# Two-layer graph network: max-pooled, then mean-aggregated, over edges in destination order

A Trainium2 kernel in raw Bass, and a series of changes to it. Each change is traced through the code, then its result is given.

Edges lie over 128 partitions with 1563 steps each, and the kernel scans them twice: phase 0 keeps a running maximum per destination node, phase 1 a running sum. At every step the Scalar engine multiplies a source row by its edge weight into PSUM, the Vector engine combines it with the previous step in S, and the Sync engine stores S to DRAM in blocks of 16 steps. Source rows come from three places: Pool gathers into G, rows of x gathered early into XR and projected on chip, and one-hot products of "quads" whose codes are loaded into SE. The buffers U and CP are shared by tenants whose lives follow each other. Semaphores such as s_mul, s_cmb, s_sst, s_sp and s_si order the engines, and each engine works through its own queue in order.

## The inputs

The reference program's inputs, by name, type and shape:

~~~text
x: float32 [12500, 128]
src: int32 [200000]
dst: int32 [200000]
edge_attr_128: float32 [200000, 128]
edge_weight: float32 [200000]
L0_gnn_W_pool: float32 [128, 128]
L0_gnn_b_pool: float32 [128]
L0_gnn_W1_self: float32 [128, 128]
L0_gnn_W1_neigh: float32 [128, 128]
L0_gnn_b1: float32 [128]
L0_gnn_W2_self: float32 [128, 128]
L0_gnn_W2_neigh: float32 [128, 128]
L0_gnn_b2: float32 [128]
~~~

## The kernel

This version passes the check below. Parts that the changes do not touch are left out, as marked.

~~~python
from contextlib import ExitStack
import concourse.bass as bass
from concourse import mybir
P = 128
D = 128
N = 12500
E = 200000
NT = 98
NP = NT * P
TS = 1563
EP = TS * P
T = 16
NB = (TS + T - 1) // T
GT = 4
NGR = (NT + GT - 1) // GT
NG = 16
NX = 16
NS = 3
RW = D + 1
NRS = 3
K = 88
LOADS = [1, 1, 2, 4, 5, 6, 6]
NGX = NGR + K // GT
XAT = {128 + 6 * i: i for i in range(K)}
SEQ = [t for t in range(TS) if t not in XAT]
NJ = NT // 2
SPL = 40
SPL1 = 160
Q1 = [(0, 568 + 64 * i, 64) for i in range(15)]
Q2 = [(1, SPL + 59 * i, 59) for i in range(25)]
QUADS = Q1 + Q2
QN = len(QUADS)
K1 = len(Q1) * NJ
NHOT = 4
def quad_steps(u):
    phase, t, n = QUADS[u]
    t = (t + n + 25) // 4 * 4
    while t % 16 == 8 or phase == 0 and any(t + i in XAT for i in range(4)):
        t += 4
    return range(t, t + 4)
def quad_mul(u):
    return QUADS[u][0] * TS + quad_steps(u)[-1] + 1
PICKS = {(phase, t + j * n // NJ): [] for phase, t, n in QUADS for j in range(NJ)}
for u, (phase, t, n) in enumerate(QUADS):
    for j in range(NJ):
        PICKS[phase, t + j * n // NJ].append((u, j))
SOURCES = {(phase, max(t // T - 3, 0)): u for u, (phase, t, n) in enumerate(QUADS)}
TAKEN = {(phase, t + n + 7): u for u, (phase, t, n) in enumerate(QUADS)}
READ = {(phase, t + n + 11): u for u, (phase, t, n) in enumerate(QUADS)}
SPLIT = [(g, k) for r in range(0, NGR, 2) for k in range(3) for g in range(r, min(r + 2, NGR))]
SPLIT_STEPS = [{n: SPL1 + 4 * n for n in range(len(SPLIT))}, {n: n // 2 for n in range(len(SPLIT))}]
SPLIT_PLACES = [{t: [n for n in places if places[n] == t] for t in places.values()} for places in SPLIT_STEPS]
assert max(SPLIT_PLACES[1]) < SPL
SCALAR_LAG = 6
PAT = {(QUADS[u][0], t): (u, i) for u in range(QN) for i, t in enumerate(quad_steps(u))}
GORD = [(0, t) for t in SEQ if (0, t) not in PAT] + [(1, t) for t in range(TS) if (1, t) not in PAT]
SLOT = {pt: n for n, pt in enumerate(GORD)}
AT = {t: n for n, t in enumerate(SEQ)}
H0 = 3
HE = 92
HS = 34
def slot_of(phase, t):
    return SLOT.get((phase, t))
def column(t):
    return XAT[t] if t in XAT else K + AT[t]
NEG = -1.0e38
TINY = 1e-12
ALU = mybir.AluOpType
ACT = mybir.ActivationFunctionType
# ... lines 70 to 72 left out
TWO = 0x40000000
U8 = mybir.dt.uint8
def tiles_of(g):
    if g >= NGR:
        return range(NGR * GT + (g - NGR) * GT, NGR * GT + (g - NGR + 1) * GT)
    return range(g * GT, min(g * GT + GT, NT))
def steps_of(b):
    return range(b * T, min(b * T + T, TS))
def hist_of(b):
    early = 2 * (HS - H0)
    if b < HS:
        return [k for k in (2 * (b - H0), 2 * (b - H0) + 1) if k >= 0]
    return [k for k in range(early, NB) if HS + (k - early) * (HE - HS) // (NB - early) == b]
AHEAD = 16
OWN_FIRST, OWN_EACH = 120, 57
OWN = {OWN_FIRST + OWN_EACH * g: g for g in range(NGR + 1)}
assert max(OWN) + AHEAD < TS and OWN_FIRST > len(SPLIT) + AHEAD
def own_groups(b):
    return [g for g in range(3 * b, 3 * b + 3) if 0 <= g < NGR]
def own_load_block(g):
    return (OWN_FIRST + OWN_EACH * g - AHEAD) // T - 2
def own_store_block(g):
    return (OWN_FIRST + OWN_EACH * (g + 1)) // T + 1
def build(nc, x, src, srcq, dstx, ew, w_pool, b_pool, w1s, w1n, b1, w2s, w2n, b2, out):
    feat = nc.dram_tensor("feat_tab", (NP, D), F32).ap()
    htab = nc.dram_tensor("h_tab", (NP, D), F32).ap()
    scan1 = nc.dram_tensor("scan1", (EP, RW), F32).ap()
    scan2 = nc.dram_tensor("scan2", (EP, D), F32).ap()
    own1tab = nc.dram_tensor("own1_tab", (NP, D), F32).ap()
    owntab = nc.dram_tensor("own_tab", (NP, D), F32).ap()
    codes = nc.dram_tensor("codes", (QN, 8 * P), BF16).ap()
    with ExitStack() as ctx:
        def sb(name, shape, dt=F32):
            return ctx.enter_context(nc.sbuf_tensor(name, shape, dt))
        def ps(name, shape, dt=F32):
            return ctx.enter_context(nc.psum_tensor(name, shape, dt))
        def sem(name):
            return ctx.enter_context(nc.semaphore(name))
        A = sb("A", [P, NT, D])
        AB = A[:, :, :].rearrange("p n d -> p (n d)").bitcast(BF16).rearrange("p (n k d) -> p n k d", k=2, d=D)
        G = sb("G", [P, NG, D])
        S = sb("S", [P, NS, T, RW])
        S2 = S[:, :, :, :].rearrange("p n t d -> p n (t d)")[:, :, 0:T * D].rearrange("p n (t d) -> p n t d", d=D)
        SR = (S, S2)
        TMP = S[:, NS - 1, :, :].rearrange("p t d -> p (t d)")[:, 0:TS]
        SRC = sb("SRC", [P, TS], I32)
        nh, nl = T * NT, T * P
        CP = sb("CP", [P, nh + nl])
        CUR = CP[:, 0:TS].bitcast(I32)
        PRV = CP[:, nh:nh + TS].bitcast(I32)
        HI = CP[:, 0:nh].bitcast(BF16).rearrange("p (k n t) -> p k n t", k=4, t=8)
        LO = CP[:, nh:nh + nl].bitcast(BF16).rearrange("p (k n t) -> p k n t", k=4, t=8)
        EW = sb("EW", [P, TS])
        M = sb("M", [P, TS])
        C = sb("C", [P, TS])
        WS = sb("WS", [P, TS])
        HL = sb("HL", [P, TS + 1])
        HB = HL[:, :].bitcast(BF16)[:, 0:TS]
        LB = HL[:, :].bitcast(BF16)[:, TS + 1:2 * TS + 1]
        U = sb("U", [P, K * D])
        XR = U[:, :].rearrange("p (k d) -> p k d", d=D)
        LO1 = U[:, 0:NT * P // 2].bitcast(BF16).rearrange("p (n d) -> p n d", d=D)
        PB = (U[:, NT * P // 2:NT * P // 2 + 28 * P], CP[:, 0:28 * P])
        SE = [v[:, 0:8 * P].rearrange("p (k n) -> p k n", k=2) for v in PB]
        HOT = [v[:, 8 * P:24 * P].bitcast(BF16).rearrange("p (k n) -> p k n", k=NHOT) for v in PB]
        ROWS = [v[:, 24 * P:28 * P] for v in PB]
        at = [0]
        def part(*shape):
            n = 1
            for k in shape:
                n *= k
            at[0] += n
            assert at[0] <= K * D
            v = U[:, at[0] - n:at[0]]
            return v.rearrange("p (a b c) -> p a b c", b=shape[1], c=shape[2])
        NR = part(NRS, GT, RW)
        NTT = part(2, GT, P)
        RST = part(3, GT, D)
        X = part(3, GT, D)
        LU = (K * D - at[0]) // (GT * P // 2) * GT
        LOU = U[:, at[0]:at[0] + LU * P // 2].bitcast(BF16).rearrange("p (n d) -> p n d", d=D)
        LOH = HL[:, 0:(NT - LU) * P // 2].bitcast(BF16).rearrange("p (n d) -> p n d", d=D)
        BB = sb("BB", [P, D])
# ... lines 156 to 158 left out
        QX = first[:, 0:8 * P]
        QB = first[:, 8 * P:12 * P].bitcast(BF16)
        F = sb("F", [P, 3, GT, D])
        FR = sb("FR", [P, RW])
        CX = sb("CX", [P, P + 1])
        W = sb("W", [P, 5, D])
        BO = [sb(f"BO{i}", [P, D]) for i in range(2)]
# ... lines 166 to 181 left out
        iot = scr[:, :].bitcast(I32)
        eps5 = sb("eps5", [P, 1])
        neg = sb("neg", [P, 1])
        st6 = sb("st6", [P, 2, GT, 6])
# ... lines 186 to 225 left out
        s_fst = [sem(f"s_fst{i}") for i in range(3)]
        s_v = sem("s_v")
        s_dg = sem("s_dg")
        s_bc = sem("s_bc")
        s_q = sem("s_q")
        s_g = [sem(f"s_g{i}") for i in range(NG)]
        s_xg = [sem(f"s_xg{i}") for i in range(NX)]
        s_mul = sem("s_mul")
        s_cmb = sem("s_cmb")
        s_wc = sem("s_wc")
        s_ws = sem("s_ws")
# ... lines 237 to 241 left out
        s_hist = sem("s_hist")
        s_hc = sem("s_hc")
        s_cum = sem("s_cum")
        s_e = sem("s_e")
# ... lines 246 to 250 left out
        s_fg = sem("s_fg")
        s_ff = sem("s_ff")
        s_fs = sem("s_fs")
        s_n = [sem(f"s_n{i}") for i in range(NRS * GT)]
        s_sc = sem("s_sc")
        s_mt = sem("s_mt")
        s_nt = sem("s_nt")
        s_mm = sem("s_mm")
        s_rst = sem("s_rst")
        s_ssq = sem("s_ssq")
        s_nsq = sem("s_nsq")
        s_rn = sem("s_rn")
        s_hn = sem("s_hn")
        s_hst = [sem(f"s_hst{i}") for i in range(3)]
        s_qt = sem("s_qt")
        s_qh = sem("s_qh")
        s_qp = sem("s_qp")
        s_qc = sem("s_qc")
        s_x2 = [sem(f"s_xx{i}") for i in range(3)]
# ... lines 270 to 283 left out
        def rows(tab, g):
            n = len(tiles_of(g))
            return tab[g * GT * P:(g * GT + n) * P, :].rearrange("(j p) d -> p j d", p=P)
        def uses(slot, n, of):
            return len(range(slot, of, n))
        def all_done(eng, sems, of, times=1):
            for i, s in enumerate(sems):
                eng.wait_ge(s, 16 * uses(i, len(sems), of) * times)
        def arrived(eng, sems, i, of=0, times=1):
            n = len(sems)
            eng.wait_ge(sems[i % n], 16 * (times * uses(i % n, n, of) + i // n + 1))
        iota2 = pC[:, :].bitcast(BF16).rearrange("p (n t) -> p n t", t=8)
        def bank(g):
            return g % 2 if g < NGR else 0
        def low_tile(phase, j):
            if phase == 0:
                return LO1[:, j, :]
            return LOU[:, j, :] if j < LU else LOH[:, j - LU, :]
        def third(phase, g, k):
            r = tiles_of(g)
            a, c = r[0], r[-1] + 1
            if k < 2:
                return AB[:, a:c, k, :]
            if phase == 0:
                return LO1[:, a:c, :]
            return LOU[:, a:c, :] if c <= LU else LOH[:, a - LU:c - LU, :]
        def split_done(eng, phase, g, k):
            before = phase * 3 * len(range(g % 2, NGR, 2))
            eng.wait_ge(s_sd[g % 2], before + 3 * (g // 2) + k + 1)
        def scaled(t):
            return (pT, pM)[t // 4 % 2][1][:, t % 4, :]
        def picked(u):
            second = (pR[0], pC)[QUADS[u][0]]
            return (pM[0][:, :, :].rearrange("p a b -> p (a b)"), second[:, :])[u % 2]
        def sources(phase):
            return (pR[1], pH)[phase][:, :]
        def raw(g):
            if g >= NGR:
                return XR[:, (g - NGR) * GT:(g - NGR + 1) * GT, :]
            return A[:, g * GT:g * GT + len(tiles_of(g)), :]
        def in_quad(bank, n):
            return bank[:, 0:n * P].rearrange("p (k n) -> p k n", k=n)
        def turned(g):
            return F[:, g % 3, :, :] if g >= NGR else raw(g)
        def projected(g):
            return raw(g) if g >= NGR else F[:, g % 3, 0:len(tiles_of(g)), :]
        def raw_arrived(eng, g):
            if g >= NGR:
                for i in range((g - NGR) * GT, (g - NGR + 1) * GT):
                    arrived(eng, s_xg, i)
            else:
                eng.wait_ge(s_x[max(i for i in range(len(LOADS)) if sum(LOADS[:i]) <= g)], 16)
        block = ctx.enter_context(nc.Block())
        @block.sync
        def _(sp):
            def load_x(g):
                sp.dma_start(X[:, g % 3, 0:len(tiles_of(g)), :], rows(x, g)).then_inc(s_x2[g % 3], 16)
            sp.dma_start(SRC[:, 0:K], src[:, 0:K]).then_inc(s_srcx, 16)
            g = 0
            for i, n in enumerate(LOADS):
# ... lines 344 to 349 left out
                if i == 3:
                    sp.dma_start(SRC[:, K:TS], src[:, K:TS]).then_inc(s_src, 16)
                    sp.dma_start(CUR[:, :], dstx[1:EP + 1].rearrange("(p t) -> p t", p=P)).then_inc(s_dst, 16)
                    sp.dma_start(PRV[:, :], dstx[0:EP].rearrange("(p t) -> p t", p=P)).then_inc(s_dst, 16)
                    sp.dma_start(EW[:, :], ew.rearrange("(p t) -> p t", p=P)).then_inc(s_ew, 16)
                    sp.dma_start(QX[0:QN, 4 * P:8 * P].bitcast(I32), srcq).then_inc(s_qi, 16)
            for i, b in enumerate((b1, b2)):
                sp.dma_start(BO[i][:, :], b.rearrange("(a d) -> a d", a=1).to_broadcast([P, D])).then_inc(s_b, 16)
            for i, w in enumerate((w1s, w1n, w2s, w2n)):
                sp.dma_start(W[:, i + 1, :], w).then_inc(s_b, 16)
            for g in range(NGR):
# ... lines 361 to 364 left out
            def store_blocks(phase):
# ... lines 366 to 368 left out
                for b in range(NB):
                    r = steps_of(b)
                    if (phase, b) in SOURCES:
                        load_sources(SOURCES[phase, b])
                    if phase == 0:
                        for g in own_groups(b - 3):
# ... lines 375 to 377 left out
                    if phase:
                        for g in range(NGR):
                            if b == own_load_block(g):
                                load_nodes(g)
                            if b == own_store_block(g):
                                store_own(g)
                    sp.wait_ge(s_cmb, phase * TS + r[-1] + 1)
                    if phase == 0:
                        sp.wait_ge(s_wc, b + 1)
                    sp.dma_start(tab[:, r[0]:r[-1] + 1, :], SR[phase][:, b % NS, 0:len(r), 0:w])\
                        .then_inc(s_sst[b % NS], 16)
            def load_nodes(g):
                if g >= 3:
                    sp.wait_ge(s_qt, g - 2)
                sp.dma_start(RST[:, g % 3, 0:len(tiles_of(g)), :], rows(htab, g)).then_inc(s_ring[g % 3], 16)
            def store_own(g):
                sp.wait_ge(s_qc, g + 1)
                sp.dma_start(rows(owntab, g), F[:, g % 3, 0:len(tiles_of(g)), :]).then_inc(s_os[g % 3], 16)
            def load_own(g):
                sp.dma_start(RST[:, g % 3, 0:len(tiles_of(g)), :], rows(owntab, g)).then_inc(s_ring[g % 3], 16)
            def load_sources(u):
                phase = QUADS[u][0]
                if phase == 0:
                    sp.wait_ge(s_mul, max(t for t, i in XAT.items() if i * D < NT * P // 2 + 8 * P) + 1)
                else:
                    sp.wait_ge(s_hist, NB)
                if u >= 2:
                    sp.wait_ge(s_o2, (u - 2) * NJ + 1)
                sp.dma_start(SE[phase][:, u % 2, :].bitcast(BF16), codes[u:u + 1, :].to_broadcast([P, 8 * P]))\
                    .then_inc(s_si[u % 2], 16)
            def store_own1(g):
                sp.wait_ge(s_rc, g + 1)
                if g >= 3:
                    arrived(sp, s_os, g - 3)
                sp.dma_start(rows(own1tab, g), raw(g)).then_inc(s_os[g % 3], 16)
            def load_feat(g):
                arrived(sp, s_os, g)
                if g >= 3:
                    arrived(sp, s_ring, g - 3)
                sp.dma_start(raw(g), rows(feat, g)).then_inc(s_ring[g % 3], 16)
            def load_own1(g):
                if g >= 3:
                    sp.wait_ge(s_rst, g - 2)
                sp.dma_start(X[:, g % 3, 0:len(tiles_of(g)), :], rows(own1tab, g)).then_inc(s_ring[g % 3], 16)
# ... lines 422 to 445 left out
        def _(pool):
            pool.memset(ident[:, :], 0.0).then_inc(s_cst, 1)
            pool.memset(ones[:, :], 1.0).then_inc(s_cst, 1)
            pool.memset(upper[:, :], 1.0).then_inc(s_cst, 1)
            pool.iota(iot[:, :], pattern=[[1, P]], base=0, channel_multiplier=0).then_inc(s_cst, 1)
            pool.iota(ki[:, :], pattern=[[P, NT]], base=0, channel_multiplier=1).then_inc(s_cst, 1)
            pool.iota(qi[:, :], pattern=[[0, 1]], base=-1, channel_multiplier=TS).then_inc(s_cst, 1)
            pool.wait_ge(s_cst, 6)
            pool.affine_select(out=ident[:, :], in_=ident[:, :], compare_op=ALU.not_equal, fill=1.0,
                               base=0, pattern=[[1, P]], channel_multiplier=-1).then_inc(s_cst, 1)
            pool.affine_select(out=upper[:, :], in_=upper[:, :], compare_op=ALU.is_ge, fill=0.0,
                               base=0, pattern=[[1, P]], channel_multiplier=-1).then_inc(s_cst, 1)
            def gather(dst, table, idx, s):
                pool.indirect_dma_start(out=dst, out_offset=None, in_=table,
                                        in_offset=bass.IndirectOffsetOnAxis(ap=idx, axis=0)).then_inc(s, 16)
            def edge_phase(phase):
                table = (feat, htab)[phase]
                for t in [t for ph, t in GORD if ph == phase]:
                    n = slot_of(phase, t)
                    if n >= NG:
                        ph, before = GORD[n - NG]
                        pool.wait_ge(s_mul, ph * TS + before + 1)
                    c = column(t)
                    gather(G[:, n % NG, :], table, SRC[:, c:c + 1], s_g[n % NG])
            def fix_runs(phase):
                tab = (scan1, scan2)[phase]
                w = (RW, D)[phase]
                all_done(pool, s_sst, NB, phase + 1)
                if phase == 0:
                    pool.wait_ge(s_q, 1)
                gather(FR[:, 0:w], tab, q[:, 0:1], s_fg)
                pool.wait_ge(s_ff, phase + 1)
                pool.indirect_dma_start(out=tab, out_offset=bass.IndirectOffsetOnAxis(ap=q[:, 0:1], axis=0),
                                        in_=FR[:, 0:w], in_offset=None).then_inc(s_fs, 16)
                pool.wait_ge(s_fs, 16 * (phase + 1))
            def node_rows(phase):
                tab = (scan1, scan2)[phase]
                w = (RW, D)[phase]
                if phase == 0:
                    pool.wait_ge(s_e, 1)
                for j in range(NT):
                    g = j // GT
                    if j % GT == 0 and g >= NRS:
                        pool.wait_ge(s_mt, phase * NGR + g - NRS + 1)
                        if phase == 0:
                            pool.wait_ge(s_sc, g - NRS + 1)
                    gather(NR[:, g % NRS, j % GT, 0:w], tab, eidx[:, j:j + 1], s_n[j % (NRS * GT)])
            pool.wait_ge(s_srcx, 16)
            for t, i in XAT.items():
                if i >= NX:
                    pool.wait_ge(s_xg[i % NX], 16 * (i // NX))
                gather(XR[:, i, :], x, SRC[:, i:i + 1], s_xg[i % NX])
            pool.wait_ge(s_src, 16)
            all_done(pool, s_fst, NGR)
            edge_phase(0)
            fix_runs(0)
            node_rows(0)
            all_done(pool, s_hst, NGR)
            edge_phase(1)
            fix_runs(1)
            node_rows(1)
        @block.scalar
        def _(act):
            def deviation(g):
                r = tiles_of(g)
                act.wait_ge(s_var, g + 1)
                act.activation(sd[:, r[0]:r[-1] + 1], mv[:, r[0]:r[-1] + 1, 1], ACT.Sqrt,
                               bias=eps5[:, 0:1]).then_inc(s_sq, 1)
            def normalise(g):
                act.wait_ge(s_st, g + 1)
                for j in tiles_of(g):
                    v = raw(g)[:, j % GT, :]
                    ins = act.activation(v, v, ACT.Relu, scale=rstd[:, j:j + 1], bias=nmr[:, j:j + 1])
                ins.then_inc(s_norm, 1)
            def rectify(g):
                act.wait_ge(s_add, g + 1)
                act.activation(projected(g), projected(g), ACT.Relu).then_inc(s_feat, 1)
            act.wait_ge(s_v, 1)
            for i in range(NGR + 3):
                if i < NGR:
# ... lines 526 to 530 left out
                if i == 13:
                    act.wait_ge(s_m, 1)
                    act.activation(C[:, :], M[:, :], ACT.Identity, scale=-NEG, bias=neg[:, 0:1]).then_inc(s_c, 1)
            def multiply(phase, t):
                n = slot_of(phase, t)
# ... lines 536 to 538 left out
                    v = pT[0][:, i, :]
                elif n is None:
                    act.wait_ge(s_feat, NGR + XAT[t] // GT + 1)
                    v = XR[:, XAT[t], :]
                else:
                    arrived(act, s_g, n)
                    v = G[:, n % NG, :]
                if t % 4 == 0 and (phase or t >= 8):
                    act.wait_ge(s_cmb, phase * TS + max(t - 4, 0))
                act.activation(scaled(t), v, ACT.Copy, scale=EW[:, t:t + 1]).then_inc(s_mul, 1)
                if (phase, t) in TAKEN:
                    u = TAKEN[phase, t]
                    act.wait_ge(s_od, (u + 1) * NJ)
                    act.wait_ge(s_pq, u)
                    act.activation(ROWS[phase], picked(u), ACT.Copy).then_inc(s_ac, 1)
            def split(phase, t):
                for n in SPLIT_PLACES[phase].get(t - SCALAR_LAG, ()):
                    g, k = SPLIT[n]
                    if g % 2 == 0:
                        act.wait_ge(s_sp, phase * len(SPLIT) + n + 1)
                        if phase == 0:
                            act.wait_ge(s_mul, t + 1)
                        act.activation(third(phase, g, k), in_quad(pR[0], len(tiles_of(g))),
                                       ACT.Copy).then_inc(s_sd[0], 1)
            act.wait_ge(s_ew, 16)
            act.wait_ge(s_h0, NGR)
            all_done(act, s_fst, NGR)
            for b in range(NB):
                r = steps_of(b)
                for t in r:
                    multiply(0, t)
# ... lines 570 to 572 left out
                if b >= NS:
                    arrived(act, s_sst, b - NS)
                act.activation(S[:, b % NS, 0:len(r), D], WS[:, r[0]:r[-1] + 1], ACT.Copy).then_inc(s_wc, 1)
                if b == 1:
                    act.activation(HB[:, :], PRV, ACT.Copy)
                    act.activation(LB[:, :], CUR, ACT.Copy).then_inc(s_hl, 1)
                if 0 <= b - 1 < NGX - NGR:
                    deviation(NGR + b - 1)
                if 0 <= b - 2 < NGX - NGR:
                    normalise(NGR + b - 2)
                if 0 <= b - 5 < NGX - NGR:
                    rectify(NGR + b - 5)
            for g in range(NGR):
                r = tiles_of(g)
                act.wait_ge(s_rst, g + 1)
                for j in r:
                    ins = act.activation(F[:, g % 3, j % GT, :], RST[:, g % 3, j % GT, :], ACT.Square,
                                         accum_out=ss[:, j:j + 1])
                ins.then_inc(s_ssq, 1)
                act.wait_ge(s_ssq, g + 1)
                act.activation(nr[:, r[0]:r[-1] + 1], ss[:, r[0]:r[-1] + 1], ACT.Sqrt).then_inc(s_nsq, 1)
                act.wait_ge(s_rn, g + 1)
                for j in r:
                    ins = act.activation(A[:, j, :], RST[:, g % 3, j % GT, :], ACT.Relu,
                                         scale=rn[:, j:j + 1])
                ins.then_inc(s_hn, 1)
            act.wait_ge(s_nt, NGR)
            all_done(act, s_hst, NGR)
            for b in range(NB):
                for t in steps_of(b):
                    multiply(1, t)
                    split(1, t)
                    if t in OWN:
                        g = OWN[t]
                        if g < NGR:
                            n = len(tiles_of(g))
                            act.wait_ge(s_qt, g + 1)
                            act.activation(NTT[:, g % 2, 0:n, :], in_quad(pR[0], n), ACT.Copy).then_inc(s_qh, 1)
        @block.vector
        def _(dve):
            chain = [0]
            def link(ins):
                chain[0] += 1
                ins.then_inc(s_v, 1)
                dve.wait_ge(s_v, chain[0])
            dve.memset(neg[:, :], NEG)
            link(dve.memset(eps5[:, :], 1e-5))
            def stats(g):
                raw_arrived(dve, g)
                for j in tiles_of(g):
                    ins = dve.bn_stats(st6[:, g % 2, j % GT, :], raw(g)[:, j % GT, :])
                link(ins)
                for j in tiles_of(g):
                    ins = dve.bn_aggr(mv[:, j, :], st6[:, g % 2, j % GT, :])
                ins.then_inc(s_var, 1)
            def scales(g):
                r = tiles_of(g)
                c = slice(r[0], r[-1] + 1)
                dve.wait_ge(s_sq, g + 1)
                link(dve.reciprocal(rstd[:, c], sd[:, c]))
                dve.scalar_tensor_tensor(out=nmr[:, c], in0=mv[:, c, 0], scalar=-1.0, in1=rstd[:, c],
                                         op0=ALU.mult, op1=ALU.mult).then_inc(s_st, 1)
            def turn(g):
                dve.wait_ge(s_tp, g + 1)
                if g == NGR:
                    all_done(dve, s_fst, NGR)
                if g >= NGR + 3:
                    dve.wait_ge(s_pm, g - 2)
                dve.tensor_copy(turned(g), pT[bank(g)][:, 0:len(tiles_of(g)), :]).then_inc(s_h0, 1)
            def add_bias(g):
                dve.wait_ge(s_pm, g + 1)
                if 3 <= g < NGR:
                    arrived(dve, s_fst, g - 3)
                n = len(tiles_of(g))
                dve.tensor_tensor(projected(g), pM[bank(g)][:, 0:n, :],
                                  BB[:, :].unsqueeze(1).to_broadcast([P, n, D]), ALU.add).then_inc(s_add, 1)
            dve.wait_ge(s_bb, 16)
            for i in range(NGR + 3):
# ... lines 651 to 661 left out
                if i == 14:
                    dve.wait_ge(s_qi, 16)
                    ints = QX[0:QN, :].bitcast(I32)
                    link(dve.tensor_scalar(ints[:, 0:4 * P], ints[:, 4 * P:8 * P], P, None, ALU.add))
                    link(dve.tensor_scalar(ints, ints, 16, TWO, ALU.logical_shift_left, ALU.bitwise_or))
                    dve.tensor_copy(QB[0:QN, :], QX[0:QN, :]).then_inc(s_qe, 1)
# ... lines 668 to 671 left out
            def prelude():
                dve.tensor_copy(TMP[:, :], CUR[:, :])
                link(dve.tensor_copy(qb[:, :], qi[:, :]))
                dve.tensor_tensor(eqf[:, :], TMP[:, 0:1], TMP[:, TS - 1:TS], ALU.is_equal)
                link(dve.tensor_scalar(WS[:, :], TMP[:, :], TMP[:, 0:1], None, ALU.is_equal, ALU.add,
                                       accum_out=cnt[:, :]))
                link(dve.tensor_tensor(ac[:, :], eqf[:, :], M[:, 0:1], ALU.mult))
                dve.tensor_tensor(q[:, :], qb[:, :], cnt[:, :], ALU.add).then_inc(s_q, 1)
                link(dve.tensor_tensor_scan(TMP[:, :], M[:, :], EW[:, :], 0.0, ALU.mult, ALU.add))
                again = S[:, 1, :, :].rearrange("p t d -> p (t d)")[:, 0:4 * P]
                dve.tensor_copy(again.bitcast(BF16).rearrange("p (n t) -> p n t", t=8),
# ... lines 683 to 690 left out
                dve.wait_ge(s_bc, 1)
                link(dve.tensor_copy(abc[:, :], pC[:, 0:P]))
                link(dve.tensor_scalar(cbc[:, :], abc[:, :], -NEG, NEG, ALU.mult, ALU.add))
                link(dve.tensor_tensor_scan(cwx[:, 1:P + 1], abc[:, :], pC[:, P:2 * P], 0.0, ALU.mult, ALU.add))
                link(dve.tensor_tensor(scr[:, :], cwx[:, 0:P], ident[:, :], ALU.mult))
                link(dve.tensor_reduce(cw1[:, :], scr[:, :], mybir.AxisListType.X, ALU.add))
                dve.tensor_scalar(CUR[:, :], CUR[:, :], 127, None, ALU.bitwise_and)
                link(dve.tensor_copy(pC[:, :], again))
                dve.tensor_tensor_scan(WS[:, :], M[:, :], EW[:, :], cw1[:, 0:1], ALU.mult,
                                       ALU.add).then_inc(s_ws, 1)
            def combine(phase, t):
                b, i = t // T, t % T
                g = scaled(t)
                o = SR[phase][:, b % NS, i, 0:D]
                if i == 0 and b >= NS:
                    arrived(dve, s_sst, b - NS, phase * NB)
                elif i == 0 and phase:
                    dve.wait_ge(s_sst[b], 16 * uses(b, NS, NB))
                if t % 4 == 0:
                    dve.wait_ge(s_mul, phase * TS + min(t + 4, TS))
                if t == 0:
                    dve.tensor_copy(o, g).then_inc(s_cmb, 1)
                    return
                dve.wait_ge(s_cmb, phase * TS + t)
                prev = SR[phase][:, (t - 1) // T % NS, (t - 1) % T, 0:D]
                if phase == 0:
                    ins = dve.scalar_tensor_tensor(out=o, in0=prev, scalar=C[:, t:t + 1], in1=g,
                                                   op0=ALU.add, op1=ALU.max)
                else:
                    ins = dve.scalar_tensor_tensor(out=o, in0=prev, scalar=M[:, t:t + 1], in1=g,
                                                   op0=ALU.mult, op1=ALU.add)
                ins.then_inc(s_cmb, 1)
            def one_hots(k):
                r = steps_of(k)
                n = len(r)
                if k >= 2:
                    dve.wait_ge(s_hist, k - 1)
                for h in range(0, n, 8):
                    m = min(8, n - h)
                    c = slice(r[0] + h, r[0] + h + m)
                    v = 2 * (k % 2) + h // 8
                    dve.tensor_tensor(HI[:, v, :, 0:m], HB[:, c].unsqueeze(1).to_broadcast([P, NT, m]),
                                      iota2[:, 0:NT, 0:m], ALU.is_equal)
                    ins = dve.tensor_tensor(LO[:, v, :, 0:m], LB[:, c].unsqueeze(1).to_broadcast([P, P, m]),
                                            iota2[:, :, 0:m], ALU.is_equal)
                ins.then_inc(s_oh, 1)
            def run_ends():
                dve.wait_ge(s_hist, NB)
                dve.tensor_copy(deg[:, :], pH[:, 0:NT]).then_inc(s_hc, 1)
                dve.wait_ge(s_hc, 1)
                dve.tensor_scalar(has[:, :], deg[:, :], 1.0, None, ALU.min)
                link(dve.tensor_scalar(ef[:, :], deg[:, :], 1.0, None, ALU.max))
                link(dve.reciprocal(rdeg[:, :], ef[:, :]))
            def run_indices():
                dve.wait_ge(s_cum, 1)
                link(dve.tensor_copy(tot[:, :], pC[:, 0:NT]))
                link(dve.tensor_tensor_scan(inc[:, :], ones[:, 0:NT], tot[:, :], 0.0, ALU.mult, ALU.add))
                link(dve.scalar_tensor_tensor(out=ef[:, :], in0=inc[:, :], scalar=-1.0, in1=tot[:, :],
                                              op0=ALU.add, op1=ALU.subtract))
                link(dve.tensor_tensor(inc[:, :], ef[:, :], pC[:, 256:256 + NT], ALU.add))
                dve.tensor_scalar(eidx[:, :], inc[:, :], 0.0, None, ALU.max).then_inc(s_e, 1)
            def carry(phase):
                w = (abc, cbc)[phase == 0]
                dve.wait_ge(s_lt, phase + 1)
                dve.tensor_tensor_scan(CX[:, 1:P + 1], w[:, :], pC[:, 0:P], 0.0,
                                       (ALU.mult, ALU.add)[phase == 0],
                                       (ALU.add, ALU.max)[phase == 0]).then_inc(s_cx, 1)
                dve.wait_ge(s_cp, phase + 1)
                link(dve.tensor_scalar(scr[:, :], pC[:, P:2 * P], (M, C)[phase == 0][:, 0:1], None,
                                       (ALU.mult, ALU.add)[phase == 0]))
                dve.wait_ge(s_fg, 16 * (phase + 1))
                dve.tensor_tensor(FR[:, 0:D], FR[:, 0:D], scr[:, :],
                                  (ALU.add, ALU.max)[phase == 0]).then_inc(s_ff, 1)
            def pick(u, j):
                phase, k = QUADS[u][0], u * NJ + j
                if j == 0:
                    arrived(dve, s_si, u)
                    dve.wait_ge(s_o2, k)
                    link(dve.tensor_copy(sources(phase), SE[phase][:, u % 2, :]))
                if k >= NHOT:
                    dve.wait_ge(s_od, max(phase * K1, k - NHOT + 1))
                dve.tensor_scalar(HOT[phase][:, k % NHOT, :], sources(phase).bitcast(BF16), kcode[:, j:j + 1], None,
                                  ALU.is_equal).then_inc(s_o2, 1)
            def split(phase, t):
                for n in SPLIT_PLACES[phase].get(t, ()):
                    g, k = SPLIT[n]
                    if g % 2:
                        if (phase, g, k) == (1, 1, 0):
                            all_done(dve, s_hst, NGR)
                        dve.wait_ge(s_sp, phase * len(SPLIT) + n + 1)
                        dve.tensor_copy(third(phase, g, k), in_quad(pR[1], len(tiles_of(g)))).then_inc(s_sd[1], 1)
            def add_own1(g):
                dve.wait_ge(s_rp, g + 1)
                n = len(tiles_of(g))
                dve.tensor_tensor(raw(g), in_quad(pR[g % 2], n), BO[0][:, :].unsqueeze(1).to_broadcast([P, n, D]),
                                  ALU.add).then_inc(s_rc, 1)
            def keep_own(g):
                dve.wait_ge(s_qp, g + 1)
                if g >= 3:
                    arrived(dve, s_os, g - 3, NGR)
                n = len(tiles_of(g))
                dve.tensor_tensor(F[:, g % 3, 0:n, :], in_quad(pR[1], n),
                                  BO[1][:, :].unsqueeze(1).to_broadcast([P, n, D]), ALU.add).then_inc(s_qc, 1)
# ... lines 794 to 834 left out
            def copy_rows(phase, g):
                n = len(tiles_of(g))
                dve.wait_ge(s_mt, phase * NGR + g + 1)
                dve.tensor_copy(NTT[:, g % 2, 0:n, :], pT[g % 2][:, 0:n, :]).then_inc(s_nt, 1)
            def own_part(phase, j):
                return (X, RST)[phase][:, j // GT % 3, j % GT, :]
            def add_scaled(phase, g, to):
                dve.wait_ge(s_mm, phase * NGR + g + 1)
                arrived(dve, s_ring, g, NGR, (1, 3)[phase])
                for j in tiles_of(g):
                    ins = dve.scalar_tensor_tensor(out=to[:, j % GT, :], in0=pM[g % 2][:, j % GT, :],
                                                   scalar=(sc1, sc2)[phase][:, j:j + 1], in1=own_part(phase, j),
                                                   op0=ALU.mult, op1=ALU.add)
                return ins
            for i in range(NGR + 1):
                if i >= 1:
                    g = i - 1
                    if g >= 3:
                        dve.wait_ge(s_hn, g - 2)
                    add_scaled(0, g, RST[:, g % 3, :, :]).then_inc(s_rst, 1)
                if i < NGR:
                    node_scales(i)
# ... lines 857 to 886 left out
        def _(pe):
            def project(o, lhs, w):
                return pe.matmul(o, lhs, W[:, w, :], start=True, stop=True)
            def turn(g):
                pe.wait_ge(s_norm, g + 1)
                if g >= 2:
                    pe.wait_ge(s_h0, g - 1 if g < NGR else g)
                for j in tiles_of(g):
                    ins = pe.transpose(pT[bank(g)][:, j % GT, :], raw(g)[:, j % GT, :], ident[:, :])
                ins.then_inc(s_tp, 1)
            def pool_features(g):
                pe.wait_ge(s_h0, g + 1)
                if g >= 2:
                    pe.wait_ge(s_add, g - 1 if g < NGR else g)
                for j in tiles_of(g):
                    ins = project(pM[bank(g)][:, j % GT, :], turned(g)[:, j % GT, :], 0)
                ins.then_inc(s_pm, 1)
# ... lines 904 to 911 left out
            def histogram(k):
                pe.wait_ge(s_oh, k + 1)
                r = steps_of(k)
                for i, t in enumerate(r):
                    v = 2 * (k % 2) + i // 8
                    ins = pe.matmul(pH[:, 0:NT], LO[:, v, :, i % 8], HI[:, v, :, i % 8],
                                    start=(t == 0), stop=(t == TS - 1))
                ins.then_inc(s_hist, 1)
            def read_picked(u):
                pe.wait_ge(s_ac, u + 1)
                if u >= 1:
                    pe.wait_ge(s_mul, quad_mul(u - 1))
                for i in range(4):
                    ins = pe.transpose(pT[0][:, i, :], ROWS[QUADS[u][0]][:, i * P:(i + 1) * P], ident[:, :])
                ins.then_inc(s_pq, 1)
# ... lines 927 to 945 left out
            def project_own1(g):
                if g >= 2:
                    pe.wait_ge(s_rc, g - 1)
                n = len(tiles_of(g))
                for i, j in enumerate(tiles_of(g)):
                    ins = project(in_quad(pR[g % 2], n)[:, i, :], A[:, j, :], 1)
                ins.then_inc(s_rp, 1)
            def split(phase, n):
                g, k = SPLIT[n]
                o = in_quad(pR[g % 2], len(tiles_of(g)))
                if k:
                    split_done(pe, phase, g, k - 1)
                    pe.matmul(o, nident[:, :], third(phase, g, k - 1), start=False, stop=True,
                              skip_group_check=True).then_inc(s_sp, 1)
                else:
                    if phase == 0:
                        pe.wait_ge(s_rc, NGR)
                        arrived(pe, s_ring, g)
                    if g >= 2:
                        split_done(pe, phase, g - 2, 2)
                    pe.matmul(o, ident[:, :], raw(g), start=True, stop=True).then_inc(s_sp, 1)
            for b in range(NB):
# ... lines 968 to 977 left out
                for t in steps_of(b):
# ... lines 979 to 984 left out
                    if t == T * (HE + 2):
                        pe.wait_ge(s_hc, 1)
                        pe.matmul(pC[:, 256:256 + NT], upper[:, :], deg[:, :], start=True, stop=True)
                        pe.matmul(pC[:, 0:NT], ones[:, :], deg[:, :], start=True,
                                  stop=True).then_inc(s_cum, 1)
            def carry(phase):
                pe.wait_ge(s_cmb, (phase + 1) * TS)
                last = TS - 1
                pe.transpose(pC[:, 0:P], SR[phase][:, last // T % NS, last % T, 0:D], ident[:, :]).then_inc(s_lt, 1)
                pe.wait_ge(s_cx, phase + 1)
                pe.transpose(pC[:, P:2 * P], CX[:, 0:P], ident[:, :]).then_inc(s_cp, 1)
# ... lines 996 to 1011 left out
            def turn_own(g):
                if g >= 1:
                    pe.wait_ge(s_qh, g)
                arrived(pe, s_ring, g, NGR, 2)
                n = len(tiles_of(g))
                for i in range(n):
                    ins = pe.transpose(in_quad(pR[0], n)[:, i, :], RST[:, g % 3, i, :], ident[:, :])
                ins.then_inc(s_qt, 1)
            def project_own(g):
                pe.wait_ge(s_qh, g + 1)
                if g >= 1:
                    pe.wait_ge(s_qc, g)
                n = len(tiles_of(g))
                for i in range(n):
                    ins = project(in_quad(pR[1], n)[:, i, :], NTT[:, g % 2, i, :], 3)
                ins.then_inc(s_qp, 1)
# ... lines 1028 to 1041 left out
_NAMES = ["x", "src", "srcq", "dstx", "ew", "w_pool", "b_pool", "w1s", "w1n", "b1", "w2s", "w2n", "b2"]
def kernel(x, src, dst, edge_attr_128, edge_weight, L0_gnn_W_pool, L0_gnn_b_pool, L0_gnn_W1_self,
# ... lines 1044 to 1046 left out
    from concourse.bass_utils import run_bass_kernel_spmd
    def filled(a, before, n, value):
        a = np.asarray(a)
        o = np.full((n,) + a.shape[1:], value, a.dtype)
        o[before:before + a.shape[0]] = a
        return o
# ... lines 1053 to 1062 left out
    for name, a in zip(_NAMES, given):
        a = np.ascontiguousarray(np.asarray(a))
        arrays[f"in_{name}"] = a
        args.append(nc.dram_tensor(f"in_{name}", a.shape, mybir.dt.from_np(a.dtype), kind="ExternalInput").ap())
    out = nc.dram_tensor("out_0", (NP, D), F32, kind="ExternalOutput").ap()
# ... lines 1068 to 1071 left out
~~~

## The check

Each version is built for the chip and then run in the instruction-level simulator with its race detector on. The run must end, and the outputs must be finite and agree with the reference within bounds. A version can fail by a data race (a PSUM bank conflict among them), a semaphore race, a deadlock, NaN or inf, wrong values, a read of memory that it has not written, or a refusal by the build. The simulator fills memory that was never written with NaN and refuses most reads of bytes that still belong to an earlier tile.

## Change 1, to the kernel above

~~~diff
--- before.py
+++ after.py
@@ -13,7 +13,7 @@
 NB = (TS + T - 1) // T
 GT = 4
 NGR = (NT + GT - 1) // GT
-NG = 16
+NG = 20
 NX = 16
 NS = 3
 RW = D + 1
@@ -31,15 +31,19 @@
 QUADS = Q1 + Q2
 QN = len(QUADS)
 K1 = len(Q1) * NJ
-NHOT = 4
+NHOT = 6
 def quad_steps(u):
     phase, t, n = QUADS[u]
     t = (t + n + 25) // 4 * 4
     while t % 16 == 8 or phase == 0 and any(t + i in XAT for i in range(4)):
         t += 4
     return range(t, t + 4)
+def through(phase, t):
+    return phase * TS + min(t // 4 * 4 + 4, TS)
+def ends_group(t):
+    return t % 4 == 3 or t == TS - 1
 def quad_mul(u):
-    return QUADS[u][0] * TS + quad_steps(u)[-1] + 1
+    return through(QUADS[u][0], quad_steps(u)[-1])
 PICKS = {(phase, t + j * n // NJ): [] for phase, t, n in QUADS for j in range(NJ)}
 for u, (phase, t, n) in enumerate(QUADS):
     for j in range(NJ):
@@ -117,7 +121,7 @@
         TMP = S[:, NS - 1, :, :].rearrange("p t d -> p (t d)")[:, 0:TS]
         SRC = sb("SRC", [P, TS], I32)
         nh, nl = T * NT, T * P
-        CP = sb("CP", [P, nh + nl])
+        CP = sb("CP", [P, (12 + 4 * NHOT) * P])
         CUR = CP[:, 0:TS].bitcast(I32)
         PRV = CP[:, nh:nh + TS].bitcast(I32)
         HI = CP[:, 0:nh].bitcast(BF16).rearrange("p (k n t) -> p k n t", k=4, t=8)
@@ -132,10 +136,11 @@
         U = sb("U", [P, K * D])
         XR = U[:, :].rearrange("p (k d) -> p k d", d=D)
         LO1 = U[:, 0:NT * P // 2].bitcast(BF16).rearrange("p (n d) -> p n d", d=D)
-        PB = (U[:, NT * P // 2:NT * P // 2 + 28 * P], CP[:, 0:28 * P])
+        nq = (12 + 4 * NHOT) * P
+        PB = (U[:, NT * P // 2:NT * P // 2 + nq], CP[:, 0:nq])
         SE = [v[:, 0:8 * P].rearrange("p (k n) -> p k n", k=2) for v in PB]
-        HOT = [v[:, 8 * P:24 * P].bitcast(BF16).rearrange("p (k n) -> p k n", k=NHOT) for v in PB]
-        ROWS = [v[:, 24 * P:28 * P] for v in PB]
+        HOT = [v[:, 12 * P:nq].bitcast(BF16).rearrange("p (k n) -> p k n", k=NHOT) for v in PB]
+        ROWS = [v[:, 8 * P:12 * P] for v in PB]
         at = [0]
         def part(*shape):
             n = 1
@@ -257,7 +262,6 @@
         s_nt = sem("s_nt")
         s_mm = sem("s_mm")
         s_rst = sem("s_rst")
-        s_ssq = sem("s_ssq")
         s_nsq = sem("s_nsq")
         s_rn = sem("s_rn")
         s_hn = sem("s_hn")
@@ -398,7 +402,7 @@
             def load_sources(u):
                 phase = QUADS[u][0]
                 if phase == 0:
-                    sp.wait_ge(s_mul, max(t for t, i in XAT.items() if i * D < NT * P // 2 + 8 * P) + 1)
+                    sp.wait_ge(s_mul, through(0, max(t for t, i in XAT.items() if i * D < NT * P // 2 + nq)))
                 else:
                     sp.wait_ge(s_hist, NB)
                 if u >= 2:
@@ -464,7 +468,7 @@
                     n = slot_of(phase, t)
                     if n >= NG:
                         ph, before = GORD[n - NG]
-                        pool.wait_ge(s_mul, ph * TS + before + 1)
+                        pool.wait_ge(s_mul, through(ph, before))
                     c = column(t)
                     gather(G[:, n % NG, :], table, SRC[:, c:c + 1], s_g[n % NG])
             def fix_runs(phase):
@@ -545,7 +549,9 @@
                     v = G[:, n % NG, :]
                 if t % 4 == 0 and (phase or t >= 8):
                     act.wait_ge(s_cmb, phase * TS + max(t - 4, 0))
-                act.activation(scaled(t), v, ACT.Copy, scale=EW[:, t:t + 1]).then_inc(s_mul, 1)
+                ins = act.activation(scaled(t), v, ACT.Copy, scale=EW[:, t:t + 1])
+                if ends_group(t):
+                    ins.then_inc(s_mul, t % 4 + 1)
                 if (phase, t) in TAKEN:
                     u = TAKEN[phase, t]
                     act.wait_ge(s_od, (u + 1) * NJ)
@@ -557,7 +563,7 @@
                     if g % 2 == 0:
                         act.wait_ge(s_sp, phase * len(SPLIT) + n + 1)
                         if phase == 0:
-                            act.wait_ge(s_mul, t + 1)
+                            act.drain()
                         act.activation(third(phase, g, k), in_quad(pR[0], len(tiles_of(g))),
                                        ACT.Copy).then_inc(s_sd[0], 1)
             act.wait_ge(s_ew, 16)
@@ -586,10 +592,9 @@
                 r = tiles_of(g)
                 act.wait_ge(s_rst, g + 1)
                 for j in r:
-                    ins = act.activation(F[:, g % 3, j % GT, :], RST[:, g % 3, j % GT, :], ACT.Square,
+                    act.activation(F[:, g % 3, j % GT, :], RST[:, g % 3, j % GT, :], ACT.Square,
                                          accum_out=ss[:, j:j + 1])
-                ins.then_inc(s_ssq, 1)
-                act.wait_ge(s_ssq, g + 1)
+                act.drain()
                 act.activation(nr[:, r[0]:r[-1] + 1], ss[:, r[0]:r[-1] + 1], ACT.Sqrt).then_inc(s_nsq, 1)
                 act.wait_ge(s_rn, g + 1)
                 for j in r:
@@ -610,13 +615,10 @@
                             act.activation(NTT[:, g % 2, 0:n, :], in_quad(pR[0], n), ACT.Copy).then_inc(s_qh, 1)
         @block.vector
         def _(dve):
-            chain = [0]
             def link(ins):
-                chain[0] += 1
-                ins.then_inc(s_v, 1)
-                dve.wait_ge(s_v, chain[0])
+                dve.drain()
             dve.memset(neg[:, :], NEG)
-            link(dve.memset(eps5[:, :], 1e-5))
+            dve.memset(eps5[:, :], 1e-5).then_inc(s_v, 1)
             def stats(g):
                 raw_arrived(dve, g)
                 for j in tiles_of(g):
@@ -709,9 +711,9 @@
                 if t % 4 == 0:
                     dve.wait_ge(s_mul, phase * TS + min(t + 4, TS))
                 if t == 0:
-                    dve.tensor_copy(o, g).then_inc(s_cmb, 1)
+                    dve.tensor_copy(o, g)
                     return
-                dve.wait_ge(s_cmb, phase * TS + t)
+                dve.drain()
                 prev = SR[phase][:, (t - 1) // T % NS, (t - 1) % T, 0:D]
                 if phase == 0:
                     ins = dve.scalar_tensor_tensor(out=o, in0=prev, scalar=C[:, t:t + 1], in1=g,
@@ -719,7 +721,8 @@
                 else:
                     ins = dve.scalar_tensor_tensor(out=o, in0=prev, scalar=M[:, t:t + 1], in1=g,
                                                    op0=ALU.mult, op1=ALU.add)
-                ins.then_inc(s_cmb, 1)
+                if ends_group(t):
+                    ins.then_inc(s_cmb, t % 4 + 1)
             def one_hots(k):
                 r = steps_of(k)
                 n = len(r)
@@ -737,7 +740,7 @@
             def run_ends():
                 dve.wait_ge(s_hist, NB)
                 dve.tensor_copy(deg[:, :], pH[:, 0:NT]).then_inc(s_hc, 1)
-                dve.wait_ge(s_hc, 1)
+                dve.drain()
                 dve.tensor_scalar(has[:, :], deg[:, :], 1.0, None, ALU.min)
                 link(dve.tensor_scalar(ef[:, :], deg[:, :], 1.0, None, ALU.max))
                 link(dve.reciprocal(rdeg[:, :], ef[:, :]))
~~~

The change enlarges G to twenty slots and HOT to six, moves ROWS, counts s_mul and s_cmb once per group of four steps, and replaces several same-engine waits with drains. Two things are to be checked: whether every wait on s_mul and s_cmb names a count reached with the grouped increments, and whether load_sources' s_mul wait in phase 0 can be met before the scan stores queued behind it are needed.

`ends_group(t)` lets s_mul and s_cmb rise by four at t % 4 == 3 and by three at t = 1562, so in each phase they pass 4, 8, ..., 1560, 1563. combine asks for `min(t + 4, TS)` at t % 4 == 0, multiply for t - 4, the stores for the end of a block, carry for whole phases; the gathers and quad_mul use `through`. All these counts occur.

load_sources(0) is keyed to block 568 // 16 - 3 = 32 and stands before that block's store on the Sync queue. nq is 36 * 128 = 4608, so `i * D < NT * P // 2 + nq` admits i = 84, read at step 632, and the wait names 636.

combine(0, 560) opens block 35 and needs the store of block 32, through `arrived(dve, s_sst, b - NS, phase * NB)`. s_cmb therefore stays at 560. multiply(0, 568) needs s_cmb at 564, so s_mul stays at 568. Sync waits for Scalar, Scalar for Vector, and Vector for the store that Sync holds behind its wait.

Verdict: it deadlocks.

Result: the version deadlocked.

~~~text
DeadlockException: Deadlock detected!
simulate(): machine quiescent with 43 timeline(s) still parked — deadlock:
  core 0 I-15608: parked on SemWait { wait: SyncWait { sync_type: semaphore, id: 168, ant_name: Some("s_cmb"), wait_mode: sem_ge_imm, wait_value: Some(564), wait_reg: None }, receive_overhead_ns: 8 }
  core 0 I-15610: parked on DeviceAcquire { device: Engine { engine: Activation, component: WAIT_STAGE }, role: OTHER, parts: DeviceParts { mask: 65535, mode: 0 } }
  core 0 I-15612: parked on DeviceAcquire { device: Engine { engine: Activation, component: WAIT_STAGE }, role: OTHER, parts: DeviceParts { mask: 65535, mode: 0 } }
  core 0 I-15613: parked on DeviceAcquire { device: Engine { engine: Activation, component: WAIT_STAGE }, role: OTHER, parts: DeviceParts { mask: 65535, mode: 0 } }
[cut]
~~~

## Change 2, to the kernel above

~~~diff
--- before.py
+++ after.py
@@ -586,10 +586,9 @@
                 r = tiles_of(g)
                 act.wait_ge(s_rst, g + 1)
                 for j in r:
-                    ins = act.activation(F[:, g % 3, j % GT, :], RST[:, g % 3, j % GT, :], ACT.Square,
+                    act.activation(F[:, g % 3, j % GT, :], RST[:, g % 3, j % GT, :], ACT.Square,
                                          accum_out=ss[:, j:j + 1])
-                ins.then_inc(s_ssq, 1)
-                act.wait_ge(s_ssq, g + 1)
+                act.drain()
                 act.activation(nr[:, r[0]:r[-1] + 1], ss[:, r[0]:r[-1] + 1], ACT.Sqrt).then_inc(s_nsq, 1)
                 act.wait_ge(s_rn, g + 1)
                 for j in r:
~~~

The change replaces the Scalar engine's increment of and wait on s_ssq, between the Square activations and the Sqrt, with a drain of that engine. Two things are to be checked: whether the accumulated sums in ss have all landed before the Sqrt activation reads them, and whether no remaining instruction waits for s_ssq, which is no longer incremented.

For each group the Scalar engine issues one Square per tile, four for g = 0 to 23 and two for g = 24. Each writes one column of ss through `accum_out=ss[:, j:j + 1]`, and the Sqrt then reads columns r[0] to r[-1]. Queue order alone does not make an accumulator output visible to the next instruction. `act.drain()` now stands between the two. The Trainium skill (PSUM — Partial Sum Buffer) states that a drain waits for the engine to go fully idle, so no Square is in flight and every column is written when the Sqrt starts.

In the printed code s_ssq stands in its declaration, in the increment after the Squares and in `act.wait_ge(s_ssq, g + 1)`. The diff removes the last two together, 25 increments and 25 waits. The following stages use other counts: the Sqrt raises s_nsq, and the Relu pass waits on s_rn. `ins` is bound again by the second loop before `ins.then_inc(s_hn, 1)`. The silent semaphore has no waiter left.

Verdict: it passes the check.

Result: the version passed the check.

## Change 3, on top of change 2

~~~diff
--- before.py
+++ after.py
@@ -557,7 +557,7 @@
                     if g % 2 == 0:
                         act.wait_ge(s_sp, phase * len(SPLIT) + n + 1)
                         if phase == 0:
-                            act.wait_ge(s_mul, t + 1)
+                            act.drain()
                         act.activation(third(phase, g, k), in_quad(pR[0], len(tiles_of(g))),
                                        ACT.Copy).then_inc(s_sd[0], 1)
             act.wait_ge(s_ew, 16)
~~~

The change replaces the Scalar engine's wait on its own s_mul count, before a phase 0 split copy, with a drain of that engine. Two things are to be checked: whether every multiply that reads XR bytes shared with LO1 is finished before the copy to third overwrites them, and whether s_sp alone still orders that copy's read of pR[0] after the matmul.

third(0, g, 2) writes LO1 tiles 4g to 4g + 3, which are U columns 256g to 256g + 255, the XR rows 2g and 2g + 1. multiply reads those rows at steps 128 + 12g and 134 + 12g. For even g below 24 the copy is SPLIT entry 3g + 4, placed at 176 + 12g and moved by SCALAR_LAG to 182 + 12g. For g = 24 row 48 is read at 416, and entry 74 is copied at 462. The readers thus stand at least 46 steps earlier on the same queue. The Trainium skill (PSUM — Partial Sum Buffer) states that a drain waits for the engine to go fully idle, so `act.drain()` finds those reads finished.

Each split matmul carries its own `.then_inc(s_sp, 1)`, and matmuls complete in program order. Copy n still waits for n + 1 counts before it reads pR[0]; the s_mul count concerned only multiplies. Within the phase, the next split matmul into pR[0] waits in split_done on s_sd[0], which this copy raises. The change leaves the order on both sides of the read as it was.

Verdict: it passes the check.

Result: the version passed the check.

## Change 4, on top of change 3

~~~diff
--- before.py
+++ after.py
@@ -13,7 +13,7 @@
 NB = (TS + T - 1) // T
 GT = 4
 NGR = (NT + GT - 1) // GT
-NG = 16
+NG = 20
 NX = 16
 NS = 3
 RW = D + 1
@@ -21,7 +21,7 @@
 K = 88
 LOADS = [1, 1, 2, 4, 5, 6, 6]
 NGX = NGR + K // GT
-XAT = {128 + 6 * i: i for i in range(K)}
+XAT = {128 + 5 * i: i for i in range(K)}
 SEQ = [t for t in range(TS) if t not in XAT]
 NJ = NT // 2
 SPL = 40
@@ -31,15 +31,19 @@
 QUADS = Q1 + Q2
 QN = len(QUADS)
 K1 = len(Q1) * NJ
-NHOT = 4
+NHOT = 6
 def quad_steps(u):
     phase, t, n = QUADS[u]
     t = (t + n + 25) // 4 * 4
     while t % 16 == 8 or phase == 0 and any(t + i in XAT for i in range(4)):
         t += 4
     return range(t, t + 4)
+def through(phase, t):
+    return phase * TS + min(t // 4 * 4 + 4, TS)
+def ends_group(t):
+    return t % 4 == 3 or t == TS - 1
 def quad_mul(u):
-    return QUADS[u][0] * TS + quad_steps(u)[-1] + 1
+    return through(QUADS[u][0], quad_steps(u)[-1])
 PICKS = {(phase, t + j * n // NJ): [] for phase, t, n in QUADS for j in range(NJ)}
 for u, (phase, t, n) in enumerate(QUADS):
     for j in range(NJ):
@@ -117,7 +121,7 @@
         TMP = S[:, NS - 1, :, :].rearrange("p t d -> p (t d)")[:, 0:TS]
         SRC = sb("SRC", [P, TS], I32)
         nh, nl = T * NT, T * P
-        CP = sb("CP", [P, nh + nl])
+        CP = sb("CP", [P, (12 + 4 * NHOT) * P])
         CUR = CP[:, 0:TS].bitcast(I32)
         PRV = CP[:, nh:nh + TS].bitcast(I32)
         HI = CP[:, 0:nh].bitcast(BF16).rearrange("p (k n t) -> p k n t", k=4, t=8)
@@ -132,10 +136,11 @@
         U = sb("U", [P, K * D])
         XR = U[:, :].rearrange("p (k d) -> p k d", d=D)
         LO1 = U[:, 0:NT * P // 2].bitcast(BF16).rearrange("p (n d) -> p n d", d=D)
-        PB = (U[:, NT * P // 2:NT * P // 2 + 28 * P], CP[:, 0:28 * P])
+        nq = (12 + 4 * NHOT) * P
+        PB = (U[:, NT * P // 2:NT * P // 2 + nq], CP[:, 0:nq])
         SE = [v[:, 0:8 * P].rearrange("p (k n) -> p k n", k=2) for v in PB]
-        HOT = [v[:, 8 * P:24 * P].bitcast(BF16).rearrange("p (k n) -> p k n", k=NHOT) for v in PB]
-        ROWS = [v[:, 24 * P:28 * P] for v in PB]
+        HOT = [v[:, 12 * P:nq].bitcast(BF16).rearrange("p (k n) -> p k n", k=NHOT) for v in PB]
+        ROWS = [v[:, 8 * P:12 * P] for v in PB]
         at = [0]
         def part(*shape):
             n = 1
@@ -257,7 +262,6 @@
         s_nt = sem("s_nt")
         s_mm = sem("s_mm")
         s_rst = sem("s_rst")
-        s_ssq = sem("s_ssq")
         s_nsq = sem("s_nsq")
         s_rn = sem("s_rn")
         s_hn = sem("s_hn")
@@ -398,7 +402,7 @@
             def load_sources(u):
                 phase = QUADS[u][0]
                 if phase == 0:
-                    sp.wait_ge(s_mul, max(t for t, i in XAT.items() if i * D < NT * P // 2 + 8 * P) + 1)
+                    sp.wait_ge(s_mul, through(0, max(t for t, i in XAT.items() if i * D < NT * P // 2 + 8 * P)))
                 else:
                     sp.wait_ge(s_hist, NB)
                 if u >= 2:
@@ -609,13 +613,10 @@
                             act.activation(NTT[:, g % 2, 0:n, :], in_quad(pR[0], n), ACT.Copy).then_inc(s_qh, 1)
         @block.vector
         def _(dve):
-            chain = [0]
             def link(ins):
-                chain[0] += 1
-                ins.then_inc(s_v, 1)
-                dve.wait_ge(s_v, chain[0])
+                dve.drain()
             dve.memset(neg[:, :], NEG)
-            link(dve.memset(eps5[:, :], 1e-5))
+            dve.memset(eps5[:, :], 1e-5).then_inc(s_v, 1)
             def stats(g):
                 raw_arrived(dve, g)
                 for j in tiles_of(g):
@@ -708,9 +709,9 @@
                 if t % 4 == 0:
                     dve.wait_ge(s_mul, phase * TS + min(t + 4, TS))
                 if t == 0:
-                    dve.tensor_copy(o, g).then_inc(s_cmb, 1)
+                    dve.tensor_copy(o, g)
                     return
-                dve.wait_ge(s_cmb, phase * TS + t)
+                dve.drain()
                 prev = SR[phase][:, (t - 1) // T % NS, (t - 1) % T, 0:D]
                 if phase == 0:
                     ins = dve.scalar_tensor_tensor(out=o, in0=prev, scalar=C[:, t:t + 1], in1=g,
@@ -718,7 +719,8 @@
                 else:
                     ins = dve.scalar_tensor_tensor(out=o, in0=prev, scalar=M[:, t:t + 1], in1=g,
                                                    op0=ALU.mult, op1=ALU.add)
-                ins.then_inc(s_cmb, 1)
+                if ends_group(t):
+                    ins.then_inc(s_cmb, t % 4 + 1)
             def one_hots(k):
                 r = steps_of(k)
                 n = len(r)
@@ -736,7 +738,7 @@
             def run_ends():
                 dve.wait_ge(s_hist, NB)
                 dve.tensor_copy(deg[:, :], pH[:, 0:NT]).then_inc(s_hc, 1)
-                dve.wait_ge(s_hc, 1)
+                dve.drain()
                 dve.tensor_scalar(has[:, :], deg[:, :], 1.0, None, ALU.min)
                 link(dve.tensor_scalar(ef[:, :], deg[:, :], 1.0, None, ALU.max))
                 link(dve.reciprocal(rdeg[:, :], ef[:, :]))
~~~

The change spaces the XAT steps by five, enlarges G and HOT, moves ROWS, groups s_cmb increments by four steps, and replaces Vector self-waits with drains. Two things are to be checked: whether every XR row under the enlarged PB[0] is consumed before SE, HOT or ROWS overwrites it, and whether every wait on s_cmb and s_mul agrees with how each is now incremented.

PB[0] now covers U columns 6272 to 10879, the XR rows 49 to 84: SE has rows 49 to 56, ROWS 57 to 60, HOT 61 to 84. multiply reads row i at step 128 + 5i, so the last reads are at 408, 428 and 548. load_sources waits for `through(0, 408)`, 412 multiplies, before it fills SE. PICKS keys the first HOT write to step 568, after combine(0, 564), which waited for s_mul at 568. ROWS is first written after multiply(0, 639), and multiply(0, 636) waited for s_cmb at 632, which needs 632 multiplies. Every writer follows its readers. The closer spacing still leaves the rows ready: rectify(NGR + k) is queued after step 16k + 95, and the first row of that group is read at step 128 + 20k.

s_cmb passes 4, 8, ..., 1560, 1563 in each phase. multiply asks for t - 4 at t % 4 == 0, the stores for 16(b + 1) or 1563, carry for whole phases. s_mul still rises by one, so `ph * TS + before + 1` is reached as well. By the Trainium skill (PSUM — Partial Sum Buffer) a drain leaves the engine idle, so with `dve.drain()` at each step prev is written and a group's single increment covers all its steps.

Verdict: it passes the check.

Result: the version passed the check.
